# A change to a kernel

A Trainium2 kernel in raw Bass. Each change is traced through the code before it is run; then its result is given, and at the end why.

## The inputs

The reference program's inputs, by name, type and shape:

~~~text
x: float32 [1250, 768]
src: int32 [41250]
dst: int32 [41250]
edge_type_34: int32 [41250]
L0_gnn_norm_g: float32 [768]
L0_gnn_norm_b: float32 [768]
L0_gnn_W1: float32 [768, 768]
L0_gnn_a_src1: float32 [4, 192]
L0_gnn_a_dst1: float32 [4, 192]
L0_gnn_b1: float32 [768]
L0_gnn_W2: float32 [768, 192]
L0_gnn_a_src2: float32 [2, 96]
L0_gnn_a_dst2: float32 [2, 96]
L0_gnn_b2: float32 [192]
L0_gnn_Wu: float32 [960, 768]
L0_gnn_bu: float32 [768]
L1_gnn_W_rel: float32 [34, 768, 768]
L1_gnn_W_root: float32 [768, 768]
L1_gnn_b_rgcn: float32 [768]
L1_gnn_W_gcn: float32 [768, 768]
L1_gnn_b_gcn: float32 [768]
~~~

## The kernel

This version passes the check below. Parts that the changes do not touch are left out, as marked.

~~~python
from contextlib import ExitStack
import concourse.bass as bass
from concourse import mybir
ALU = mybir.AluOpType
ACT = mybir.ActivationFunctionType
AX = mybir.AxisListType
F32, F32R, F16, BF16, I32 = (mybir.dt.float32, mybir.dt.float32r, mybir.dt.float16,
                             mybir.dt.bfloat16, mybir.dt.int32)
ABSMAX = bass.bass_isa.ReduceOp.absmax
P = 128
def cdiv(a, b):
    return -(-a // b)
def program(nc, x, src, dst, etype, norm_g, norm_b, W1, a_src1, a_dst1, b1, W2, a_src2, a_dst2, b2,
            Wu, bu, W_rel, W_root, b_rgcn, W_gcn, b_gcn, out):
    N, D = x.shape
    E = src.shape[0]
    R = W_rel.shape[0]
    H1, C1 = a_src1.shape
    H2, C2 = a_src2.shape
    D2 = H2 * C2
    NT = cdiv(N, P)
    KT = D // P
    LAST = N - (NT - 1) * P
    EPS, SLOPE, BIG = 1e-5, 0.2, 1e30
    XBITS = 10
    XSCALE = float(1 << XBITS)
    def rows(n):
        return LAST if n == NT - 1 else P
    EP = max(p for p in range(1, P + 1) if E % p == 0)
    EC = E // EP
    UT = 4
    UE = UT * P
    UNITS = (E + NT * UE) // UE
    ET = UNITS * UT
    CW = N + R
    BANK = 512
    CBANKS = [(a, min(a + BANK, CW)) for a in range(0, CW, BANK)]
    NBANKS = [(a, min(a + BANK, N)) for a in range(0, N, BANK)]
    HALVES = 2
    CH = D // HALVES
    ctx = ExitStack()
    with ctx:
        def sb(name, shape, dt):
            return ctx.enter_context(nc.sbuf_tensor(name, shape, dt))
        def sem(name):
            return ctx.enter_context(nc.semaphore(name))
        bank = [ctx.enter_context(nc.psum_tensor(f"bank{i}", [P, BANK], F32)) for i in range(8)]
        A0 = 0
        B0 = A0 + NT * CW * 4
# ... lines 50 to 52 left out
        VSIZE = 22656
        arena = sb("arena", [P, (V0 + VSIZE) // 4], F32)
        def view(at, shape, dt=F32, parts=P):
            n = 1
            for s in shape:
                n *= s
            size = n * (2 if dt in (F16, BF16) else 4)
            assert at % 4 == 0 and size % 4 == 0 and at + size <= V0 + VSIZE, (at, size)
            v = arena[0:parts, at // 4:(at + size) // 4]
            if dt != F32:
                v = v.bitcast(dt)
            if len(shape) == 2:
                v = v.rearrange("p (a b) -> p a b", a=shape[0])
            elif len(shape) == 3:
                v = v.rearrange("p (a b c) -> p a b c", a=shape[0], b=shape[1])
            return v
# ... lines 69 to 73 left out
        src_s = sb("src_s", [P, ET], F32)
# ... lines 75 to 77 left out
        IDXB = 6
        idx_y = sb("idx_y", [P, ET + IDXB * UT], I32)
# ... lines 80 to 98 left out
        dinv = sb("dinv", [P, NT], F32)
        rel_inv = src_s[:, 0:NT * R].rearrange("p (b r) -> p b r", r=R)
        epsc = sb("epsc", [P, 1], F32)
        small = sb("small", [P, 8 * NT], F32)
        credit = sb("credit", [P, 8], F32)
        smalli = sb("smalli", [P, NT], I32)
        agg_oh = sb("agg_oh", [P, UT, P], F32R)
        agg_hi = sb("agg_hi", [P, UT, CH], F32R)
        agg_lo = sb("agg_lo", [P, UT, CH], F32R)
        wabs = sb("wabs", [P, 2], F32)
        wgm = sb("wgm", [P, 2], F32)
        wexp = sb("wexp", [P, 4], I32)
        wscale = sb("wscale", [P, 2], F32)
        winv = sb("winv", [P, 2], F32)
        y_dram = [nc.dram_tensor(f"y_half{q}", (R * N, CH), F32, kind="Internal").ap() for q in range(HALVES)]
        w_dram = nc.dram_tensor("rel_inv_dram", (NT * P * R, 1), F32, kind="Internal").ap()
        credit_dram = nc.dram_tensor("credit_dram", (4, 16), F32, kind="Internal").ap()
        x1_dram = nc.dram_tensor("x1_dram", (N, D), F32, kind="Internal").ap()
        ia = [A0]
        def ix(shape, dt=F32):
            n = 1
            for s in shape:
                n *= s
            v = view(ia[0], shape, dt, EP)
            ia[0] += n * 4
            return v
        src_i, dst_i, typ_i, tmp_i = (ix([EC], I32) for _ in range(4))
        one_f, two_f, dloc_f, dbk_f, lane_f, tile_f = (ix([EC]) for _ in range(6))
        ohb = ix([NT, EC])
        scan = ix([NT, EC])
        ones_e = ix([EC])
        oh_t = ohb[:, :, :].rearrange("p b c -> p (b c)").bitcast(F16)
        bu_f, bt_f = (view(ia[0] + 4 * k, [n]) for k, n in ((0, UNITS), (UNITS, ET)))
        assert ia[0] + 4 * (UNITS + ET) <= B0
        counts = view(A0, [NT, CW])
        countsf = view(A0, [NT * CW])
        out1 = view(A0, [NT, D])
        TILE = 5000
        wkA = A0 + NT * D * 4
        ring = [view(wkA + TILE * i, [N]) for i in range(4)]
        assert wkA + 4 * TILE <= B0
        h2 = view(A0, [NT, H2, C2 + 1])
        out2 = view(A0 + NT * H2 * (C2 + 1) * 4, [NT, D2])
        xnT = view(B0, [KT, N])
        cT = view(B0, [NT, N])
        xs = view(H0, [NT, D])
        h1a = view(H0, [NT, H1, C1 + 1])
# ... lines 146 to 150 left out
        NL = 15
        oh_l = view(V0, [NL, 2, P], F16)
        oh_t = oh_t[:, 0:NL * ET].rearrange("p (s t) -> p s t", s=NL)
        assert EC % NL == 0 and NL * 2 * P * 2 <= 12288
        CB = 2
        oh_s = view(V0, [CB * UT, CW], F16)
        oh_d = view(B0 + KT * N * 4, [CB * UT, P], F16)
        assert UNITS % CB == 0
        prod = [view(V0 + 12288 + i * D * 4, [D]) for i in range(2)]
        W2s = view(V0, [KT, D2 + 2 * H2])
# ... lines 161 to 172 left out
        XB = len(xt)
# ... lines 174 to 177 left out
        XH = view(H0, [KT, N], F16)
        XL = view(H0 + KT * N * 2, [KT, N], F16)
        WB = KT * CH * 4
# ... lines 181 to 189 left out
        HK = KT // HALVES
# ... lines 191 to 196 left out
        tail_oh = [view(afterV + 4 * D * 4 + i * P * 4, [P]) for i in range(2 * UT)]
        assert HK * N * 4 <= 2 * WB and NT * D * 4 <= M0 - H0 and afterV + 4 * D * 4 <= V0 + VSIZE
        assert A0 + 4 * WB + 8 * CH * 4 <= B0 and UT * CH * 4 == 2 * D * 4
        assert M0 + NT * D * 4 + UT * CH * 4 <= V0 + VSIZE and M0 + (KT + 1) * D * 4 + D * 4 <= V0 + VSIZE
        idx_loaded, w1_loaded, w2_loaded, vec_loaded = (sem(n) for n in (
            "idx_loaded", "w1_loaded", "w2_loaded", "vec_loaded"))
        XP = 2
# ... lines 204 to 208 left out
        var_ready = sem("var_ready")
        xn_ready = sem("xn_ready")
        w1a_ready = sem("w1a_ready")
        xnT_psum, xnT_ready = sem("xnT_psum"), sem("xnT_ready")
        s1_ready, s2_ready = sem("s1_ready"), sem("s2_ready")
        h_psum, h_ready = sem("h_psum"), sem("h_ready")
        part_tot, part_psum = sem("part_tot"), sem("part_psum")
        oh_ready, oh_one, oh_two, oh_free = (sem(n) for n in ("oh_ready", "oh_one", "oh_two", "oh_free"))
        sort_psum, sorted_ready = sem("sort_psum"), sem("sorted_ready")
        units_ready = sem("units_ready")
        cnt_oh = sem("cnt_oh")
        cnt_psum, cnt_copied = sem("cnt_psum"), sem("cnt_copied")
        counts_ready, mask_ready, h_ones = sem("counts_ready"), sem("mask_ready"), sem("h_ones")
        rel_inv_ready, rel_inv_stored = sem("rel_inv_ready"), sem("rel_inv_stored")
        deg_summed, deg_ready, deg_sqrt = sem("deg_summed"), sem("deg_ready"), sem("deg_sqrt")
        cT_psum, cT_ready = sem("cT_psum"), sem("cT_ready")
        row_loaded = sem("row_loaded")
        a2_loaded, w2a_ready = sem("a2_loaded"), sem("w2a_ready")
        class Gat:
            def __init__(g, name, H, C, s, s_ready, h, res, brow):
                g.s_ready = s_ready
                g.H, g.C, g.s, g.h, g.res, g.brow = H, C, s, h, res, brow
                g.per = BANK // (C + 1)
                g.banks = cdiv(NT, g.per)
                g.bc_psum, g.bc = sem(f"{name}_bc_psum"), sem(f"{name}_bc")
                g.max, g.lk, g.t, g.ex = sem(f"{name}_max"), sem(f"{name}_lk"), sem(f"{name}_t"), sem(f"{name}_ex")
                g.shift = sem(f"{name}_shift")
                g.turned = [0]
                g.p, g.pv, g.out = sem(f"{name}_p"), sem(f"{name}_pv"), sem(f"{name}_out")
            def acc(g, b, r, lo=0, hi=None):
                at = (b % g.per) * (g.C + 1)
                return bank[b // g.per][0:r, at + lo:at + (g.C + 1 if hi is None else hi)]
# ... lines 241 to 266 left out
            "wg_loaded", "scaled", "uT_psum", "uT_ready", "share_psum", "share_ready"))
        x1_added, rest_added = sem("x1_added"), sem("rest_added")
        x1_loaded = [sem("x1_loaded0"), sem("x1_loaded1")]
        gcn_psum, o_var, o_std, o_ready = sem("gcn_psum"), sem("o_var"), sem("o_std"), sem("o_ready")
        out_stored = [sem("out_stored0"), sem("out_stored1")]
        TLOW = 2048 // P
        LEVELS = cdiv(R, TLOW)
        HALF = LEVELS * N // 2
        assert LEVELS * N - HALF <= 2048 and HALF <= 2048 and (TLOW - 1) + TLOW * (HALF // N) < R
        SORT_PARTS = 11
        SORT_STEPS = EC // NL // SORT_PARTS
        H_BANK, HB = 3, 3
        H_EARLY = 2
        H_FIRST = NT
        H_ORDER = [(n, q) for q in range(HALVES) for n in range(NT)]
        assert SORT_PARTS * SORT_STEPS * NL == EC
        def h_with(m):
            left = NT * HALVES - H_FIRST
            return range(H_FIRST + left * m // SORT_PARTS, H_FIRST + left * (m + 1) // SORT_PARTS)
        PAIRS = R // 2
        STEPS = HALVES * (R + 1)
        RB = 5
        SUMS = 5
        YB = 4
        PER = cdiv(UNITS, 2 * (PAIRS - 2))
        AGG_PAIRS = UNITS // (2 * PER)
        SPLIT_AT = [1, 4, 7][:PER]
        UNIT_AT = [4, 7, 10][:PER]
        assert R % 2 == 0 and UNITS == AGG_PAIRS * 2 * PER and UNITS % 2 == 0 and AGG_PAIRS <= PAIRS - 2
        assert NT % RB == 0 and 2 * NT % YB == 0 and R * NT % YB == 0
        W_EARLY = NT - 3
        PARTS = NT // 2
        ROOT_AT = [1, 3, 5, 7]
        ROOTS = len(ROOT_AT)
        PART = 2 * ROOTS
        assert HALVES == 2 and NT % 2 == 0
        SUM_GROUPS = [(g, k) for g in range(len(NBANKS)) for k in range(HK)]
        UB = 3
        PIECES = []
# ... lines 306 to 319 left out
        REST = UNITS - PARTS * PART
        assert REST == 2 * len(PIECES)
        CHAIN = 5
        FREE = 2
        assert UT % FREE == 0
        assert UNITS % IDXB == 0 and 2 * PER % IDXB == 0 and PART * UT % len(tail_rows) == 0
        def step(q, i, j):
            return i * 2 + (q * R + j)
        def wuse(q, i, j):
            return i + (q * PAIRS + 1)
        def yslot(j, n):
            return (j * NT + n) % YB
        def yuse(q, i, j, n):
            return i * (2 * NT // YB) + (q * R * NT // YB + (j * NT + n) // YB)
        def unit(q, i, m, c):
            return i * m + (c + q * UNITS), c % 2, i * (m // 2) + (c // 2 + q * (UNITS // 2))
        def tail_slot(i, m, c, t):
            units = len(tail_rows) // UT
            assert m % units == 0 or isinstance(i, int)
            k = c % units * UT + t
            before = UNITS // 2 if k < 2 * UT else 0
            return k, (g_loaded + tail_loaded)[k], i * (m // units) + (c // units + before + 1)
        class Count:
            def __init__(self, s):
                self.s, self.n = s, 0
            def add(self, ins, k=1):
                self.n += k
                ins.then_inc(self.s, k)
                return self.n
        block = ctx.enter_context(nc.Block())
        @block.sync
        def _(sp):
            for i in range(NT // XP):
                a = i * XP
                if i < NT // XP - 1:
                    sp.dma_start(xs[:, a:a + XP, :], x[a * P:(a + XP) * P, :].rearrange("(n p) d -> p n d", p=P))\
                        .then_inc(x_loaded[i], 16)
                else:
                    for n in range(a, NT):
                        sp.dma_start(xs[0:rows(n), n, :], x[n * P:n * P + rows(n), :]).then_inc(x_loaded[i], 16)
            sp.dma_start(W1s[:, :, 0:D], W1.rearrange("(k p) o -> p k o", p=P)).then_inc(w1_loaded, 16)
            sp.dma_start(row_a[:, :], b1.partition_broadcast(P)).then_inc(row_loaded, 16)
            sp.wait_ge(counts_ready, 1)
            sp.dma_start(W2s[:, :, 0:D2], W2.rearrange("(k p) o -> p k o", p=P)).then_inc(w2_loaded, 16)
            for t, v in ((a_src2, a2s), (a_dst2, a2d)):
                sp.dma_start(v, t.rearrange("h c -> (h c)").partition_broadcast(P)).then_inc(a2_loaded, 16)
            sp.dma_start(b2row, b2.partition_broadcast(P)).then_inc(a2_loaded, 16)
            sp.wait_ge(rel_inv_ready, 1)
            sp.dma_start(w_dram.rearrange("(b p r) one -> p b (r one)", b=NT, p=P), rel_inv[:, :, :])\
                .then_inc(rel_inv_stored, 16)
            sp.wait_ge(gat1.out, H1 * gat1.banks)
            sp.dma_start(row_a[:, :], bu.partition_broadcast(P)).then_inc(row_loaded, 16)
# ... lines 372 to 376 left out
            def load(q, i, j):
                if q == HALVES:
                    v = W_root_v[:, :, j * CH:(j + 1) * CH]
                    sp.dma_start(w_raw[j], v).then_inc(w_loaded[j], 16)
                    return
                o = slice(q * CH, (q + 1) * CH)
                v = W_rel_v[:, bass.ds(i * 2 + j, 1), :, o].rearrange("p a k o -> p (a k) o")
                sp.dma_start(w_raw[j], v).then_inc(w_loaded[j], 16)
            sp.wait_ge(gat2.out, H2 * gat2.banks)
# ... lines 386 to 406 left out
            def store(q, i, j):
                for n in range(NT):
                    sp.wait_ge(r_copied, step(q, i, j) * NT + (n + 1 + RB))
                    sp.dma_start(y_dram[q][bass.ds((i * 2 + j) * N + n * P, rows(n)), :],
                                 ybuf[yslot(j, n)][0:rows(n), :]).then_inc(y_stored[yslot(j, n)], 16)
# ... lines 412 to 431 left out
            for i in range(2):
                sp.wait_ge(out_stored[i], 16 * len(range(i, NT, 2)))
        @block.gpsimd
        def _(pool):
            n = Count(pool_seq)
            nc.gpsimd.iota(iota_i, pattern=[[1, N]], base=0, channel_multiplier=0).then_inc(iota_ready, 1)
            nc.gpsimd.memset(ones[:, :], 1.0).then_inc(const_ready, 1)
            nc.gpsimd.memset(zeros[:, :], 0.0).then_inc(const_ready, 1)
            nc.gpsimd.memset(epsc[:, :], EPS).then_inc(const_ready, 1)
            nc.gpsimd.memset(s1[:, :, :], 0.0).then_inc(const_ready, 1)
            nc.gpsimd.memset(s2[:, :, :], 0.0).then_inc(const_ready, 1)
            n.add(nc.gpsimd.memset(ident[:, :], 0.0))
            n.add(nc.gpsimd.memset(tri[:, :], 1.0))
            pool.wait_ge(pool_seq, 2)
            nc.gpsimd.affine_select(out=ident[:, :], in_=ident[:, :], compare_op=ALU.not_equal, fill=1.0, base=0,
                                    pattern=[[-1, P]], channel_multiplier=1).then_inc(const_ready, 1)
            nc.gpsimd.affine_select(out=tri[:, :], in_=tri[:, :], compare_op=ALU.is_gt, fill=0.0, base=0,
                                    pattern=[[1, P]], channel_multiplier=-1).then_inc(const_ready, 1)
            pool.wait_ge(xnT_psum, len(NBANKS) * KT)
            nc.gpsimd.memset(h1a[:, :, :, C1:C1 + 1], 1.0).then_inc(h_ones, 1)
            pool.wait_ge(o1T_psum, len(NBANKS) * KT)
            nc.gpsimd.memset(h2[:, :, :, C2:C2 + 1], 1.0).then_inc(h_ones, 1)
            def largest(q, i, j):
                c = slice(j, j + 1)
                pool.wait_ge(w_max, step(q, i, j) + 1)
                pool.nop(nofuse=True)
                nc.gpsimd.partition_all_reduce(wgm[:, c], wabs[:, c], P, ABSMAX).then_inc(w_gmax, 1)
            def weigh(u):
                nc.gpsimd.tensor_copy(idx_now[:, 0, :], idx_w[:, bass.ds(u * UT, UT)]).then_inc(idx_copied, 1)
                pool.wait_ge(idx_copied, u + 1)
                pool.nop(nofuse=True)
                for t in range(UT):
                    nc.gpsimd.indirect_dma_start(
                        out=w_now[:, t:t + 1], out_offset=None, in_=w_dram,
                        in_offset=bass.IndirectOffsetOnAxis(ap=idx_now[:, 0, t:t + 1], axis=0)).then_inc(w_loaded_now[t], 16)
                for t in range(UT):
                    pool.wait_ge(w_loaded_now[t], (u + 1) * 16)
                nc.gpsimd.tensor_copy(w_s[:, bass.ds(u * UT, UT)], w_now[:, :]).then_inc(edge_w, 1)
                pool.wait_ge(edge_w, u + 1)
            def gather(q, i, m, c):
                V, place, _ = unit(q, i, m, c)
                pool.wait_ge(idx_next, V + 1)
                for t in range(UT):
                    if t % FREE == 0:
                        pool.wait_ge(e_lo, V * UT + (t + FREE))
                        pool.nop(nofuse=True)
                    nc.gpsimd.indirect_dma_start(
                        out=graw[place * UT + t], out_offset=None, in_=y_dram[q],
                        in_offset=bass.IndirectOffsetOnAxis(ap=idx_now[:, c % IDXB, t:t + 1], axis=0))\
                        .then_inc(g_loaded[place * UT + t], 16)
            def tail_gather(i, m, c):
                V = i * m + (c + (HALVES - 1) * UNITS)
                pool.wait_ge(idx_next, V + 1)
                for t in range(UT):
                    if t % FREE == 0:
                        pool.wait_ge(e_sum, V * UT + (t + FREE + UT - len(tail_rows)))
                        pool.nop(nofuse=True)
                    k, loaded, _ = tail_slot(i, m, c, t)
                    nc.gpsimd.indirect_dma_start(
                        out=tail_rows[k], out_offset=None, in_=y_dram[HALVES - 1],
                        in_offset=bass.IndirectOffsetOnAxis(ap=idx_now[:, c % IDXB, t:t + 1], axis=0)).then_inc(loaded, 16)
            def stored(q):
                for i in range(YB):
                    pool.wait_ge(y_stored[i], 16 * ((q + 1) * R * NT // YB + 1))
            largest(0, 0, 0)
            largest(0, 0, 1)
            for q in range(HALVES):
                if q:
                    stored(q - 1)
                else:
                    pool.wait_ge(rel_inv_stored, 16)
                with pool.Fori(0, AGG_PAIRS) as i:
                    for j in range(2):
# ... lines 505 to 515 left out
            stored(HALVES - 1)
            pool.wait_ge(e_lo, UNITS * UT + 2 * UT)
            with pool.Fori(0, UNITS // (2 * IDXB)) as i:
                for c in range(2 * IDXB):
                    tail_gather(i, 2 * IDXB, c)
            for c in range(UNITS // (2 * IDXB) * 2 * IDXB, UNITS):
                tail_gather(0, UNITS, c)
            pool.wait_ge(row_loaded, 48)
            for n in range(NT):
                r = rows(n)
                pool.wait_ge(x1_loaded[n % 2], 16 * (n // 2 + 1))
                pool.wait_ge(share_ready, n + 1)
                nc.gpsimd.tensor_tensor(share[0:r, n, :], share[0:r, n, :], x1t[n % 2][0:r, :], ALU.add).then_inc(x1_added, 1)
                pool.wait_ge(x1_added, n + 1)
                nc.gpsimd.tensor_tensor(share[0:r, n, :], share[0:r, n, :], row_a[0:r, :], ALU.add).then_inc(rest_added, 1)
        @block.scalar
        def _(act):
            for t, v in ((dst, dst_i), (etype, typ_i), (src, src_i)):
                act.dma_start(v, t.rearrange("(p c) -> p c", p=EP)).then_inc(idx_loaded, 16)
            col = lambda v: v.rearrange("(k p) -> p k", p=P)
            with nc.allow_non_contiguous_dma(reason="short vectors, a few hundred elements"):
# ... lines 537 to 552 left out
            def h_copy(i):
                n, q = H_ORDER[i]
                r = rows(n)
                act.wait_ge(h_psum, i + 1)
                if q == HALVES - 1:
                    nc.scalar.copy(s1[0:r, n, :], bank[H_BANK + i % HB][0:r, CH:CH + 2 * H1]).then_inc(s1_ready, 1)
                nc.scalar.copy(h1a[0:r, n, q * hh:(q + 1) * hh, 0:C1],
                               bank[H_BANK + i % HB][0:r, 0:CH].rearrange("p (h c) -> p h c", h=hh)).then_inc(h_ready, 1)
            for i in range(H_FIRST):
                h_copy(i)
            for m in range(SORT_PARTS):
                with act.Fori(m * SORT_STEPS, (m + 1) * SORT_STEPS) as i:
                    for k in range(NL):
# ... lines 566 to 568 left out
                        nc.scalar.activation(oh_l[0:EP, k, 1, :], oh_l[0:EP, k, 0, :], ACT.Copy,
                                             scale=two_f[:, at]).then_inc(oh_two, 1)
                if m:
                    for i in h_with(m - 1):
# ... lines 573 to 577 left out
            def count_copy(i, c):
                b = act.value_load(unit_bucket[0:1, bass.ds(i * CB + c, 1)], min_val=0, max_val=NT - 1)
                for j, (lo, hi) in enumerate(CBANKS):
                    act.wait_ge(cnt_psum, i * (CB * len(CBANKS)) + ((c + CB) * len(CBANKS) + j + 1))
                    nc.scalar.copy(countsf[:, bass.ds(b * CW + lo, hi - lo)],
                                   bank[j][:, 0:hi - lo]).then_inc(cnt_copied, 1)
# ... lines 584 to 586 left out
            def spread_copy(g, i, dst):
                act.wait_ge(g.bc_psum, i + 1)
                for j, (a, b) in enumerate(NBANKS):
                    ins = nc.scalar.copy(dst[:, a:b], bank[5 + j][:, 0:b - a])
                ins.then_inc(g.bc, 1)
# ... lines 592 to 603 left out
                def leaky(i):
                    h, c = divmod(i, NT)
                    r = rows(c)
                    if c == 0:
                        act.wait_ge(g.bc, g.H + 2 * h + 1)
                    if i >= 4:
                        act.wait_ge(g.pv, i - 3)
                    nc.scalar.activation(ring[i % 4][0:r, :], bc1[0:r, :], ACT.Identity,
                                         bias=mx[0:r, c, h:h + 1]).then_inc(g.lk, 1)
# ... lines 613 to 649 left out
            def high(q, i, j):
                c = j
                act.wait_ge(w_scaled, step(q, i, j) + 1)
                nc.scalar.activation(w_hi[c], w_raw[c], ACT.Copy, scale=wscale[:, c:c + 1]).then_inc(w_hi_ready, 1)
            def x1_high(n):
                r = rows(n)
                act.wait_ge(x1T_psum, n + 1)
                for j in range(2):
                    k0, k1 = (0, 4) if j == 0 else (4, KT)
                    ins = nc.scalar.activation(XH[:, k0:k1, n * P:n * P + r],
                                               bank[6 + j][:, 0:(k1 - k0) * P].rearrange("p (k n) -> p k n", n=P)[:, :, 0:r],
                                               ACT.Copy, scale=XSCALE)
                ins.then_inc(x1_hi, 1)
            def x_copy(n):
                r = rows(n)
                act.wait_ge(xT_psum, n + 1)
                if n >= 2:
                    act.wait_ge(y_psum, n - 1)
                for j in range(2):
                    k0, k1 = (0, 4) if j == 0 else (4, KT)
                    ins = nc.scalar.copy(xT[n % 2][:, k0:k1, 0:r],
                                         bank[j][:, 0:(k1 - k0) * P].rearrange("p (k n) -> p k n", n=P)[:, :, 0:r])
                ins.then_inc(xT_ready, 1)
# ... lines 673 to 684 left out
            def edge_high(q, i, m, c):
                V, place, uses = unit(q, i, m, c)
                for t in range(UT):
                    act.wait_ge(g_loaded[place * UT + t], (uses + 1) * 16)
                    act.wait_ge(e_sum, V * UT + t + 1)
                    nc.scalar.activation(agg_hi[:, t, :], graw[place * UT + t], ACT.Copy,
                                         scale=w_s[:, bass.ds((i * m + c) * UT + t, 1)]).then_inc(e_hi, 1)
                next_index(i * m + (c + IDXB), c)
            def next_index(u, c):
                nc.scalar.copy(idx_now[:, c % IDXB, :], idx_y[:, bass.ds(u * UT, UT)]).then_inc(idx_next, 1)
            def copy_out(q, i, j, n):
                c = j
                r = rows(n)
                act.wait_ge(r_psum, step(q, i, j) * NT + n + 1)
                to = ybuf[yslot(j, n)][0:r, :]
                act.wait_ge(y_stored[yslot(j, n)], (yuse(q, i, j, n) + 1) * 16)
                nc.scalar.activation(to, bank[n % RB][0:r, 0:CH], ACT.Copy, scale=winv[0:r, c:c + 1]).then_inc(r_copied, 1)
            def one_step(q, i, j, edges):
                for n in range(NT):
                    if edges and n in SPLIT_AT:
                        edge_high(q - 1, i, 2 * PER, j * PER + SPLIT_AT.index(n))
                    copy_out(q, i, j, n)
# ... lines 707 to 727 left out
            def sums_out(q, j):
                g, k = SUM_GROUPS[j]
                a, b = NBANKS[g]
                act.wait_ge(uT_psum, q * len(SUM_GROUPS) + j + 1)
                nc.scalar.copy(uT[:, k, a:b], bank[j % UB][:, 0:b - a]).then_inc(uT_ready, 1)
            def share_out(n):
                r = rows(n)
                act.wait_ge(share_psum, n + 1)
                for q in range(HALVES):
                    ins = nc.scalar.activation(share[0:r, n, q * CH:(q + 1) * CH], bank[3 + q][0:r, 0:CH], ACT.Copy,
                                               scale=dinv[0:r, n:n + 1])
                ins.then_inc(share_ready, 1)
            def piece_out(m):
                kind, j, cs = PIECES[m]
                if kind == "share":
                    share_out(j)
                elif cs[-1] == NT - 1:
                    sums_out(0, j)
            def tail_index(i, m, c):
                act.wait_ge(e_sum, i * (m * UT) + ((HALVES - 1) * UNITS + c + 2) * UT)
                next_index(i * m + (c + IDXB), c)
# ... lines 749 to 765 left out
        def _(dve):
            seq = Count(dve_seq)
            def after(ins):
                dve.wait_ge(dve_seq, seq.add(ins))
# ... lines 770 to 792 left out
            for k in range(NT):
                after(nc.vector.tensor_scalar(ohb[:, k, :], dbk_f, float(k), None, ALU.is_equal))
                after(nc.vector.tensor_tensor_scan(scan[:, k, :], ones_e, ohb[:, k, :], 0.0, ALU.mult, ALU.add))
            tot = small[0:EP, 0:NT]
            nc.vector.tensor_copy(tot, scan[:, :, EC - 1]).then_inc(part_tot, 1)
            after(nc.vector.tensor_scalar(tmp_i, typ_i, TLOW - 1, None, ALU.bitwise_and))
            after(nc.vector.scalar_tensor_tensor(one_f, tmp_i, float(P), dloc_f, ALU.mult, ALU.add))
            after(nc.vector.tensor_scalar(tmp_i, typ_i, TLOW.bit_length() - 1, None, ALU.arith_shift_right))
            after(nc.vector.scalar_tensor_tensor(two_f, tmp_i, float(N), src_i, ALU.mult, ALU.add))
            after(nc.vector.tensor_scalar(two_f, two_f, float(-HALF), None, ALU.add))
            after(nc.vector.reciprocal(dloc_f, one_f))
            after(nc.vector.tensor_tensor(two_f, two_f, dloc_f, ALU.mult))
            dve.wait_ge(part_psum, 1)
            fcnt, uend, ustart, base = (small[:, i * NT:(i + 1) * NT] for i in range(1, 5))
            after(nc.vector.tensor_scalar(smalli[:, :], bank[6][:, NT:2 * NT], float(UE - 1), None, ALU.add))
            after(nc.vector.tensor_scalar(smalli[:, :], smalli[:, :], UE.bit_length() - 1, None, ALU.arith_shift_right))
            after(nc.vector.tensor_scalar(fcnt, smalli[:, :], 1.0, None, ALU.max))
            after(nc.vector.tensor_tensor_scan(uend, ones[:, 0:NT], fcnt, 0.0, ALU.mult, ALU.add))
            after(nc.vector.tensor_tensor(ustart, uend, fcnt, ALU.subtract))
            after(nc.vector.tensor_scalar(base, ustart, float(UE), -1.0, ALU.mult, ALU.add))
            after(nc.vector.tensor_tensor(base[0:EP], base[0:EP], bank[6][0:EP, 0:NT], ALU.add))
            for k in range(NT):
                after(nc.vector.scalar_tensor_tensor(scan[:, k, :], scan[:, k, :], base[0:EP, k:k + 1], ohb[:, k, :],
                                                     ALU.add, ALU.mult))
                if k:
                    after(nc.vector.tensor_tensor(scan[:, 0, :], scan[:, 0, :], scan[:, k, :], ALU.add))
            after(nc.vector.tensor_copy(dst_i, scan[:, 0, :]))
            after(nc.vector.tensor_scalar(tmp_i, dst_i, P - 1, None, ALU.bitwise_and))
            after(nc.vector.tensor_copy(lane_f, tmp_i))
            after(nc.vector.tensor_scalar(tmp_i, dst_i, 7, None, ALU.arith_shift_right))
            after(nc.vector.tensor_copy(tile_f, tmp_i))
            after(nc.vector.tensor_scalar(bu_f, iota[:, 0:UNITS], uend[:, 0:1], None, ALU.is_ge))
            for k in range(1, NT - 1):
                after(nc.vector.scalar_tensor_tensor(bu_f, iota[:, 0:UNITS], uend[:, k:k + 1], bu_f, ALU.is_ge, ALU.add))
            after(nc.vector.tensor_copy(bt_f.rearrange("p (u t) -> p u t", t=UT),
                                        bu_f.unsqueeze(2).broadcast_to([P, UNITS, UT])))
            nc.vector.tensor_copy(unit_bucket[:, :], bu_f).then_inc(units_ready, 1)
            dve.wait_ge(w1_loaded, 16)
            dve.wait_ge(vec_loaded, 64)
            w1a_done = []
            for k in range(KT):
                for j, a in enumerate((a1s, a1d)):
                    if len(w1a_done) >= 2:
                        dve.wait_ge(dve_seq, w1a_done[-2])
                    for h in range(H1):
                        o = slice(h * C1, (h + 1) * C1)
                        ins = nc.vector.tensor_tensor_reduce(prod[j][:, o], W1s[:, k, o], a[:, o], 1.0, 0.0, ALU.mult, ALU.add,
                                                             W1s[:, k, D + j * H1 + h:D + j * H1 + h + 1])
                    w1a_done.append(seq.add(ins))
            dve.wait_ge(dve_seq, w1a_done[-1])
            nc.vector.memset(prod[0][:, 0:1], 0.0).then_inc(w1a_ready, 1)
            with dve.Fori(0, EC // NL) as i:
                for k in range(NL):
                    c = i * NL + k
                    at = bass.ds(c, 1)
                    dve.wait_ge(oh_free, c + 1)
                    nc.vector.tensor_scalar(oh_l[0:EP, k, 0, :], iota[0:EP, 0:P], lane_f[:, at], one_f[:, at],
                                            ALU.is_equal, ALU.mult).then_inc(oh_one, 1)
                    nc.vector.tensor_scalar(oh_t[0:EP, k, :], iota[0:EP, 0:ET], tile_f[:, at], None,
                                            ALU.is_equal).then_inc(oh_ready, 1)
            dve.wait_ge(sort_psum, 1)
            first, second, whole = bank[0][:, 0:ET], bank[1][:, 0:ET], idx_y[:, 0:ET]
            after(nc.vector.tensor_scalar(whole, first, -1.0, None, ALU.add))
            after(nc.vector.tensor_scalar(idx_w[:, :], whole, P - 1, None, ALU.bitwise_and))
            after(nc.vector.tensor_tensor(dst_s[:, :], whole, idx_w[:, :], ALU.min))
            after(nc.vector.tensor_scalar(whole, whole, 7, TLOW - 1, ALU.arith_shift_right, ALU.bitwise_and))
            after(nc.vector.tensor_scalar(typ_s[:, :], second, float(N - HALF), None, ALU.is_ge))
            for k in range(2, LEVELS):
                after(nc.vector.scalar_tensor_tensor(typ_s[:, :], second, float(k * N - HALF), typ_s[:, :], ALU.is_ge, ALU.add))
            after(nc.vector.scalar_tensor_tensor(src_s[:, :], typ_s[:, :], float(-N), second, ALU.mult, ALU.add))
            after(nc.vector.tensor_scalar(src_s[:, :], src_s[:, :], float(HALF), None, ALU.add))
            nc.vector.scalar_tensor_tensor(typ_s[:, :], typ_s[:, :], float(TLOW), whole, ALU.mult, ALU.add)\
                .then_inc(sorted_ready, 1)
            dve.wait_ge(sorted_ready, 1)
            nc.vector.scalar_tensor_tensor(idx_y[:, 0:ET], typ_s[:, :], float(N), src_s[:, :], ALU.mult, ALU.add)
            nc.vector.scalar_tensor_tensor(idx_y[:, ET:ET + IDXB * UT], typ_s[:, 0:IDXB * UT], float(N),
                                           src_s[:, 0:IDXB * UT], ALU.mult, ALU.add)
            after(nc.vector.scalar_tensor_tensor(bt_f, bt_f, float(P), dst_s[:, :], ALU.mult, ALU.add))
            after(nc.vector.scalar_tensor_tensor(bt_f, bt_f, float(R), typ_s[:, :], ALU.mult, ALU.add))
            after(nc.vector.tensor_scalar(idx_w[:, :], bt_f, 0.0, None, ALU.max))
            with dve.Fori(0, UNITS // CB) as i:
                for j in range(CB):
                    u = i * CB + j
                    dve.wait_ge(cnt_psum, u * len(CBANKS) + len(CBANKS))
                    nc.vector.tensor_tensor(oh_s[:, j * UT:(j + 1) * UT, N:CW],
                                            iota[:, 0:R].unsqueeze(1).broadcast_to([P, UT, R]),
                                            typ_s[:, bass.ds(u * UT, UT)].unsqueeze(2).broadcast_to([P, UT, R]),
                                            ALU.is_equal)
                    for t in range(UT):
                        at = bass.ds(u * UT + t, 1)
                        s = j * UT + t
                        nc.vector.tensor_scalar(oh_d[:, s, :], iota[:, 0:P], dst_s[:, at], None, ALU.is_equal)
# ... lines 885 to 900 left out
            def rsqrt(r, sq, v):
                after(nc.vector.reciprocal(r, sq))
                after(nc.vector.tensor_tensor(v, v, r, ALU.mult))
                after(nc.vector.tensor_tensor(v, v, r, ALU.mult))
                after(nc.vector.tensor_scalar(v, v, -0.5, 1.5, ALU.mult, ALU.add))
                after(nc.vector.tensor_tensor(r, r, v, ALU.mult))
# ... lines 907 to 929 left out
                def minus(i):
                    h, c = divmod(i, NT)
                    r = rows(c)
                    if c == 0:
                        dve.wait_ge(g.bc, g.H + 2 * h + 2)
                    dve.wait_ge(g.lk, i + 1)
                    nc.vector.scalar_tensor_tensor(ring[i % 4][0:r, :], bcL[0:r, :], g.s[0:r, c, h:h + 1],
                                                   ring[i % 4][0:r, :], ALU.add, ALU.max).then_inc(g.t, 1)
# ... lines 938 to 1004 left out
            def low(q, i, j):
                c, m = j, step(q, i, j)
                nc.vector.tensor_scalar(winv[:, c:c + 1].bitcast(I32), wexp[:, 2 * c + 1:2 * c + 2], 23, None,
                                        ALU.logical_shift_left).then_inc(w_chain, 1)
                dve.wait_ge(w_chain, (m + 1) * CHAIN)
                dve.wait_ge(w_hi_ready, m + 1)
                nc.vector.scalar_tensor_tensor(w_lo[c], w_raw[c], wscale[:, c:c + 1], w_hi[c],
                                               ALU.mult, ALU.subtract).then_inc(w_lo_ready, 1)
            dve.wait_ge(row_loaded, 32)
            def x1_low(n):
                r = rows(n)
                dve.wait_ge(x1_hi, n + 1)
                for j in range(2):
                    k0, k1 = (0, 4) if j == 0 else (4, KT)
                    ins = nc.vector.scalar_tensor_tensor(
                        XL[:, k0:k1, n * P:n * P + r],
                        bank[6 + j][:, 0:(k1 - k0) * P].rearrange("p (k n) -> p k n", n=P)[:, :, 0:r], XSCALE,
                        XH[:, k0:k1, n * P:n * P + r], ALU.mult, ALU.subtract)
                ins.then_inc(x1_lo, 1)
            def layernorm(y, r, n, sem_var, sem_std, done_):
                nc.vector.bn_stats(stats[0:r, n, 0:6], y[0:r, 0:D // 2])
                after(nc.vector.bn_stats(stats[0:r, n, 6:12], y[0:r, D // 2:D]))
                after(nc.vector.bn_aggr(mv[0:r, n, :], stats[0:r, n, :]))
                c = slice(n, n + 1)
                nc.vector.tensor_scalar(rstd[0:r, c], mv[0:r, n, 1:2], EPS, None, ALU.add).then_inc(sem_var, 1)
                dve.wait_ge(sem_std, n + 1)
                rsqrt(small[0:r, c], sd[0:r, c], rstd[0:r, c])
                nc.vector.tensor_scalar(y[0:r, :], y[0:r, :], mv[0:r, n, 0:1], small[0:r, c],
                                        ALU.subtract, ALU.mult).then_inc(done_, 1)
# ... lines 1034 to 1053 left out
            def edge_low(q, i, m, c):
                V, place, _ = unit(q, i, m, c)
                for t in range(UT):
                    at = bass.ds((i * m + c) * UT + t, 1)
                    dve.wait_ge(e_sum, V * UT + t + 1)
                    nc.vector.tensor_scalar(agg_oh[:, t, :], iota[:, 0:P], dst_s[:, at], None, ALU.is_equal)
                    dve.wait_ge(e_hi, V * UT + (t + 1 + 2 * UT))
                    nc.vector.scalar_tensor_tensor(agg_lo[:, t, :], graw[place * UT + t], w_s[:, at],
                                                   agg_hi[:, t, :].bitcast(F32), ALU.mult, ALU.subtract).then_inc(e_lo, 1)
            def tail_onehot(i, m, c):
                V, place, _ = unit(HALVES - 1, i, m, c)
                for t in range(UT):
                    at = bass.ds((i * m + c) * UT + t, 1)
                    dve.wait_ge(e_sum, V * UT + (t + 1 + UT - 2 * UT))
                    nc.vector.tensor_scalar(tail_oh[place * UT + t], iota[:, 0:P], dst_s[:, at], w_s[:, at],
                                            ALU.is_equal, ALU.mult).then_inc(e_oh, 1)
            def edge_add(q, i, m, c, roots=0):
                V, place, _ = unit(q, i, m, c)
                b = dve.value_load(unit_bucket[0:1, bass.ds(i * m + c, 1)], min_val=0, max_val=NT - 1)
                o = bass.ds(b * D + q * CH, CH)
                dve.wait_ge(e_sum, V * UT + 2 * UT)
                dve.wait_ge(e_added, V + 2)
                dve.wait_ge(root_added, roots + ROOTS)
                nc.vector.tensor_tensor(hs_flat[:, o], hs_flat[:, o], bank[SUMS + place][:, 0:CH], ALU.add).then_inc(e_added, 1)
            nc.vector.memset(credit[:, 4:5], 0.0).then_inc(e_lo, 2 * UT)
            nc.vector.memset(credit[:, 5:6], 0.0).then_inc(e_added, 2)
# ... lines 1080 to 1116 left out
            def last_part(i):
                q = HALVES - 1
                for c in range(PART):
                    tail_onehot(i, PART, c + 1)
                    edge_add(q, i, PART, c, i * ROOTS + sum(at <= c for at in ROOT_AT))
                    if c + 1 in ROOT_AT:
                        root_add(i, ROOT_AT.index(c + 1))
# ... lines 1124 to 1157 left out
        def _(pe):
# ... lines 1159 to 1171 left out
            def h_product(i):
                n, q = H_ORDER[i]
                r = rows(n)
                if i >= HB:
                    pe.wait_ge(h_ready, i - HB + 1)
                o = slice(q * CH, (q + 1) * CH + (2 * H1 if q == HALVES - 1 else 0))
                for k in range(KT):
                    ins = nc.tensor.matmul(bank[H_BANK + i % HB][0:r, 0:o.stop - o.start], xnT[:, k, n * P:n * P + r],
                                           W1s[:, k, o], start=(k == 0), stop=(k == KT - 1))
                ins.then_inc(h_psum, 1)
            for f in range(2):
                ins = nc.tensor.matmul(bank[f][:, 0:ET], zeros[:, :], iota[:, 0:ET], start=True, stop=True)
            ins.then_inc(oh_free, NL)
            pe.wait_ge(w1_loaded, 16)
            for i in range(H_EARLY):
# ... lines 1187 to 1189 left out
            nc.tensor.matmul(bank[6][:, NT:2 * NT], ones[0:EP, :], small[0:EP, 0:NT], start=True,
                             stop=True).then_inc(part_psum, 1)
            for i in range(H_EARLY, H_FIRST):
                h_product(i)
            for m in range(SORT_PARTS):
# ... lines 1195 to 1205 left out
                for i in h_with(m):
                    h_product(i)
            nc.tensor.matmul(bank[6][:, 0:8], zeros[:, :], iota[:, 0:8], start=True, stop=True).then_inc(sort_psum, 1)
            pe.wait_ge(h_ready, NT * HALVES)
            pe.wait_ge(sorted_ready, 1)
# ... lines 1211 to 1280 left out
            def degrees(h):
                for n in range(NT * h // H1, NT * (h + 1) // H1):
                    r = rows(n)
                    for c in range(NT):
                        rc = rows(c)
                        ins = nc.tensor.matmul(bank[0][0:r, n:n + 1], cT[0:rc, c, n * P:n * P + r], ones[0:rc, 0:1],
                                               start=(c == 0), stop=(c == NT - 1))
                if h == H1 - 1:
                    ins.then_inc(deg_summed, 1)
                    pe.wait_ge(deg_ready, 1)
# ... lines 1291 to 1326 left out
            def x1_turn(n):
                r = rows(n)
                pe.wait_ge(x1_ready, n + 1)
                if n:
                    pe.wait_ge(x1_lo, n)
                for k in range(KT):
                    ins = nc.tensor.transpose(bank[6 + k // 4][:, (k % 4) * P:(k % 4) * P + r],
                                              yt[n % 2][0:r, k * P:(k + 1) * P], ident[0:r, 0:r])
                ins.then_inc(x1T_psum, 1)
            def x_turn(n):
                r = rows(n)
                pe.wait_ge(xt_loaded[n % XB], 16 * (n // XB + 1))
                for k in range(KT):
                    ins = nc.tensor.transpose(bank[k // 4][:, (k % 4) * P:(k % 4) * P + r],
                                              xt[n % XB][0:r, k * P:(k + 1) * P], ident[0:r, 0:r])
                ins.then_inc(xT_psum, 1)
# ... lines 1343 to 1363 left out
            def edge_sum(q, i, m, c):
                V, place, _ = unit(q, i, m, c)
                acc = bank[SUMS + place][:, 0:CH]
                pe.wait_ge(e_added, V + 1)
                for t in range(UT):
                    pe.wait_ge(e_lo, V * UT + (t + 1 + 2 * UT))
                    nc.tensor.matmul(acc, agg_oh[:, t, :], agg_hi[:, t, :], start=(t == 0), stop=False)
                    nc.tensor.matmul(acc, agg_oh[:, t, :], agg_lo[:, t, :], start=False, stop=(t == UT - 1))\
                        .then_inc(e_sum, 1)
            def tail_sum(i, m, c):
                V, place, _ = unit(HALVES - 1, i, m, c)
                acc = bank[SUMS + place][:, 0:CH]
                pe.wait_ge(e_added, V + 1)
                for t in range(UT):
                    k, loaded, uses = tail_slot(i, m, c, t)
                    pe.wait_ge(e_oh, (i * m + c) * UT + (t + 1))
                    pe.wait_ge(loaded, uses * 16)
                    nc.tensor.matmul(acc, tail_oh[place * UT + t], tail_rows[k], start=(t == 0), stop=(t == UT - 1))\
                        .then_inc(e_sum, 1)
            def product(n, c, acc):
                at = slice(n * P, n * P + rows(n)) if isinstance(n, int) else n
                for k in range(KT):
                    xh, xl = XH[:, k, at], XL[:, k, at]
                    nc.tensor.matmul(acc, xh, w_hi[c][:, k, :], start=(k == 0), stop=False)
                    nc.tensor.matmul(acc, xh, w_lo[c][:, k, :], start=False, stop=False)
                    ins = nc.tensor.matmul(acc, xl, w_hi[c][:, k, :], start=False, stop=(k == KT - 1))
                return ins
            def one_step(q, i, j, edges):
                pe.wait_ge(w_lo_ready, step(q, i, j) + 1)
                for n in range(NT):
                    if edges and n in UNIT_AT:
                        edge_sum(q - 1, i, 2 * PER, j * PER + UNIT_AT.index(n))
                    pe.wait_ge(r_copied, step(q, i, j) * NT + (n + 1))
                    product(n, j, bank[n % RB][0:rows(n), 0:CH]).then_inc(r_psum, 1)
                if edges and NT in UNIT_AT:
                    edge_sum(q - 1, i, 2 * PER, j * PER + UNIT_AT.index(NT))
# ... lines 1400 to 1410 left out
            def last_part(i):
                for c in range(PART):
                    if c in ROOT_AT:
                        k = ROOT_AT.index(c)
                        pe.wait_ge(root_added, i * ROOTS + (k + 1))
                        n, r = i * 2 + k // 2, P
                        if isinstance(i, int):
                            r, at = rows(n), n
                        else:
                            at = bass.ds(n * P, P)
                        product(at, k % 2, bank[k][0:r, 0:CH]).then_inc(root_psum, 1)
                    tail_sum(i, PART, c)
# ... lines 1423 to 1441 left out
            def times_wg(q, n, first_bank):
                r = rows(n)
                for o in range(HALVES):
                    for k in range(HK):
                        ins = nc.tensor.matmul(bank[first_bank + o][0:r, 0:CH], uT[:, k, n * P:n * P + r],
                                               Wg[:, q * HK + k, o * CH:(o + 1) * CH], start=(k == 0), stop=(k == HK - 1))
                return ins
# ... lines 1449 to 1471 left out
_INS = ['x', 'src', 'dst', 'edge_type_34', 'L0_gnn_norm_g', 'L0_gnn_norm_b', 'L0_gnn_W1', 'L0_gnn_a_src1',
        'L0_gnn_a_dst1', 'L0_gnn_b1', 'L0_gnn_W2', 'L0_gnn_a_src2', 'L0_gnn_a_dst2', 'L0_gnn_b2', 'L0_gnn_Wu',
        'L0_gnn_bu', 'L1_gnn_W_rel', 'L1_gnn_W_root', 'L1_gnn_b_rgcn', 'L1_gnn_W_gcn', 'L1_gnn_b_gcn']
_OUTS = [((1250, 768), 'float32')]
def kernel(**inputs):
# ... lines 1477 to 1482 left out
    for name in _INS:
        a = _np.ascontiguousarray(inputs[name])
        arrays[f"in_{name}_dram"] = a
        args.append(nc.dram_tensor(f"in_{name}_dram", a.shape, _mybir.dt.from_np(a.dtype), kind="ExternalInput").ap())
    for i, (shape, dtype) in enumerate(_OUTS):
        dt = _mybir.dt.from_np(_np.dtype(dtype))
        args.append(nc.dram_tensor(f"out_{i}_dram", shape, dt, kind="ExternalOutput").ap())
# ... lines 1490 to 1494 left out
~~~

## The check

Each version is built for the chip and then run in the instruction-level simulator with its race detector on. The run must end, and the outputs must be finite and agree with the reference within bounds. A version can fail by a data race, a semaphore race, a deadlock, NaN or inf, wrong values, a read of memory that it has not written, or a refusal by the build. The simulator fills memory that was never written with NaN and refuses most reads of bytes that still belong to an earlier tile.

## Change 1, to the kernel above

~~~diff
--- before.py
+++ after.py
@@ -112,6 +112,7 @@
         winv = sb("winv", [P, 2], F32)
         y_dram = [nc.dram_tensor(f"y_half{q}", (R * N, CH), F32, kind="Internal").ap() for q in range(HALVES)]
         w_dram = nc.dram_tensor("rel_inv_dram", (NT * P * R, 1), F32, kind="Internal").ap()
+        placed_dram = nc.dram_tensor("placed_dram", (P * ET, 2), F32, kind="Internal").ap()
         credit_dram = nc.dram_tensor("credit_dram", (4, 16), F32, kind="Internal").ap()
         x1_dram = nc.dram_tensor("x1_dram", (N, D), F32, kind="Internal").ap()
         ia = [A0]
@@ -129,7 +130,12 @@
         ones_e = ix([EC])
         oh_t = ohb[:, :, :].rearrange("p b c -> p (b c)").bitcast(F16)
         bu_f, bt_f = (view(ia[0] + 4 * k, [n]) for k, n in ((0, UNITS), (UNITS, ET)))
-        assert ia[0] + 4 * (UNITS + ET) <= B0
+        SCAT = 75
+        scatV = ia[0] + 4 * (UNITS + ET)
+        pay = view(scatV, [SCAT, 2], F32, EP)
+        place = view(scatV + SCAT * 8, [SCAT], I32, EP)
+        placed = view(scatV + SCAT * 12, [ET, 2])
+        assert scatV + SCAT * 12 + ET * 8 <= B0
         counts = view(A0, [NT, CW])
         countsf = view(A0, [NT * CW])
         out1 = view(A0, [NT, D])
@@ -215,6 +221,7 @@
         part_tot, part_psum = sem("part_tot"), sem("part_psum")
         oh_ready, oh_one, oh_two, oh_free = (sem(n) for n in ("oh_ready", "oh_one", "oh_two", "oh_free"))
         sort_psum, sorted_ready = sem("sort_psum"), sem("sorted_ready")
+        scat_moved, scat_ready = sem("scat_moved"), sem("scat_ready")
         units_ready = sem("units_ready")
         cnt_oh = sem("cnt_oh")
         cnt_psum, cnt_copied = sem("cnt_psum"), sem("cnt_copied")
@@ -273,13 +280,13 @@
         LEVELS = cdiv(R, TLOW)
         HALF = LEVELS * N // 2
         assert LEVELS * N - HALF <= 2048 and HALF <= 2048 and (TLOW - 1) + TLOW * (HALF // N) < R
-        SORT_PARTS = 11
-        SORT_STEPS = EC // NL // SORT_PARTS
+        SORT_STEPS = 1
+        SORT_PARTS = (EC - SCAT) // NL // SORT_STEPS
         H_BANK, HB = 3, 3
         H_EARLY = 2
         H_FIRST = NT
         H_ORDER = [(n, q) for q in range(HALVES) for n in range(NT)]
-        assert SORT_PARTS * SORT_STEPS * NL == EC
+        assert SORT_PARTS * SORT_STEPS * NL == EC - SCAT
         def h_with(m):
             left = NT * HALVES - H_FIRST
             return range(H_FIRST + left * m // SORT_PARTS, H_FIRST + left * (m + 1) // SORT_PARTS)
@@ -359,6 +366,12 @@
                         sp.dma_start(xs[0:rows(n), n, :], x[n * P:n * P + rows(n), :]).then_inc(x_loaded[i], 16)
             sp.dma_start(W1s[:, :, 0:D], W1.rearrange("(k p) o -> p k o", p=P)).then_inc(w1_loaded, 16)
             sp.dma_start(row_a[:, :], b1.partition_broadcast(P)).then_inc(row_loaded, 16)
+            sp.wait_ge(scat_ready, 1)
+            sp.dma_start(placed_dram.rearrange("(p t) k -> p (t k)", p=P), placed.rearrange("p t k -> p (t k)"))\
+                .then_inc(scat_moved, 16)
+            sp.wait_ge(scat_moved, 16 * (SCAT + 1))
+            sp.dma_start(placed.rearrange("p t k -> p (t k)"), placed_dram.rearrange("(p t) k -> p (t k)", p=P))\
+                .then_inc(scat_moved, 16)
             sp.wait_ge(counts_ready, 1)
             sp.dma_start(W2s[:, :, 0:D2], W2.rearrange("(k p) o -> p k o", p=P)).then_inc(w2_loaded, 16)
             for t, v in ((a_src2, a2s), (a_dst2, a2d)):
@@ -447,8 +460,16 @@
                                     pattern=[[-1, P]], channel_multiplier=1).then_inc(const_ready, 1)
             nc.gpsimd.affine_select(out=tri[:, :], in_=tri[:, :], compare_op=ALU.is_gt, fill=0.0, base=0,
                                     pattern=[[1, P]], channel_multiplier=-1).then_inc(const_ready, 1)
+            nc.gpsimd.memset(placed, 0.0).then_inc(scat_ready, 1)
             pool.wait_ge(xnT_psum, len(NBANKS) * KT)
             nc.gpsimd.memset(h1a[:, :, :, C1:C1 + 1], 1.0).then_inc(h_ones, 1)
+            pool.wait_ge(scat_moved, 16)
+            pool.wait_ge(scat_ready, 2)
+            pool.nop(nofuse=True)
+            for c in range(SCAT):
+                nc.gpsimd.indirect_dma_start(
+                    out=placed_dram, out_offset=bass.IndirectOffsetOnAxis(ap=place[:, c:c + 1], axis=0),
+                    in_=pay[:, c, :], in_offset=None).then_inc(scat_moved, 16)
             pool.wait_ge(o1T_psum, len(NBANKS) * KT)
             nc.gpsimd.memset(h2[:, :, :, C2:C2 + 1], 1.0).then_inc(h_ones, 1)
             def largest(q, i, j):
@@ -800,6 +821,8 @@
             after(nc.vector.tensor_scalar(tmp_i, typ_i, TLOW.bit_length() - 1, None, ALU.arith_shift_right))
             after(nc.vector.scalar_tensor_tensor(two_f, tmp_i, float(N), src_i, ALU.mult, ALU.add))
             after(nc.vector.tensor_scalar(two_f, two_f, float(-HALF), None, ALU.add))
+            nc.vector.tensor_copy(pay[:, :, 0], one_f[:, EC - SCAT:EC])
+            nc.vector.tensor_copy(pay[:, :, 1], two_f[:, EC - SCAT:EC])
             after(nc.vector.reciprocal(dloc_f, one_f))
             after(nc.vector.tensor_tensor(two_f, two_f, dloc_f, ALU.mult))
             dve.wait_ge(part_psum, 1)
@@ -821,6 +844,8 @@
             after(nc.vector.tensor_copy(lane_f, tmp_i))
             after(nc.vector.tensor_scalar(tmp_i, dst_i, 7, None, ALU.arith_shift_right))
             after(nc.vector.tensor_copy(tile_f, tmp_i))
+            nc.vector.scalar_tensor_tensor(place, lane_f[:, EC - SCAT:EC], float(ET), tile_f[:, EC - SCAT:EC],
+                                           ALU.mult, ALU.add).then_inc(scat_ready, 1)
             after(nc.vector.tensor_scalar(bu_f, iota[:, 0:UNITS], uend[:, 0:1], None, ALU.is_ge))
             for k in range(1, NT - 1):
                 after(nc.vector.scalar_tensor_tensor(bu_f, iota[:, 0:UNITS], uend[:, k:k + 1], bu_f, ALU.is_ge, ALU.add))
@@ -841,7 +866,7 @@
                     w1a_done.append(seq.add(ins))
             dve.wait_ge(dve_seq, w1a_done[-1])
             nc.vector.memset(prod[0][:, 0:1], 0.0).then_inc(w1a_ready, 1)
-            with dve.Fori(0, EC // NL) as i:
+            with dve.Fori(0, (EC - SCAT) // NL) as i:
                 for k in range(NL):
                     c = i * NL + k
                     at = bass.ds(c, 1)
@@ -851,8 +876,10 @@
                     nc.vector.tensor_scalar(oh_t[0:EP, k, :], iota[0:EP, 0:ET], tile_f[:, at], None,
                                             ALU.is_equal).then_inc(oh_ready, 1)
             dve.wait_ge(sort_psum, 1)
-            first, second, whole = bank[0][:, 0:ET], bank[1][:, 0:ET], idx_y[:, 0:ET]
-            after(nc.vector.tensor_scalar(whole, first, -1.0, None, ALU.add))
+            dve.wait_ge(scat_moved, 16 * (SCAT + 2))
+            second, whole = src_s[:, :], idx_y[:, 0:ET]
+            after(nc.vector.scalar_tensor_tensor(whole, bank[0][:, 0:ET], -1.0, placed[:, :, 0], ALU.add, ALU.add))
+            after(nc.vector.tensor_tensor(second, bank[1][:, 0:ET], placed[:, :, 1], ALU.add))
             after(nc.vector.tensor_scalar(idx_w[:, :], whole, P - 1, None, ALU.bitwise_and))
             after(nc.vector.tensor_tensor(dst_s[:, :], whole, idx_w[:, :], ALU.min))
             after(nc.vector.tensor_scalar(whole, whole, 7, TLOW - 1, ALU.arith_shift_right, ALU.bitwise_and))
~~~

### Trace

1. The hunks, in order.
- A DRAM tensor `placed_dram`, (P*ET, 2) F32.
- Arena views `pay`, `place`, `placed` after `bt_f`, with a new assert.
- Semaphores `scat_moved` and `scat_ready`.
- `SORT_STEPS = 1` and `SORT_PARTS = (EC - SCAT) // NL`.
- SP: wait `scat_ready` 1, store `placed`, wait `scat_moved` 16*76, load `placed`.
- Pool: memset of `placed` incrementing `scat_ready`, then after two waits 75 indirect scatters.
- DVE: two copies into `pay`; `place` written, incrementing `scat_ready`; a shorter one-hot loop; a new combination of banks 0 and 1 with `placed`.

2. Sizes. N = 1250, D = 768, NT = 10, KT = 6. With R = 34, CW = 1284. The assertions on UNITS, PER and EC are met by EC = 330, EP = 125, E = 41250: UNITS = 46370 // 512 = 90, ET = 360, PER = 3. The `ix` views take 31 * 330 * 4 = 40920 bytes, `bu_f` and `bt_f` take 1800, which gives 42720. `pay` and `place` take 900 and `placed` takes 2880, so the end is 46500. B0 is 10 * 1284 * 4 = 51360. The assert holds with 4860 bytes over.

3. Is a later tenant of that space writing too early? `counts` spans A0 to B0, so it covers `placed`. `count_copy` waits on `cnt_psum`. The one-hots for those counts are produced by DVE after it has read `placed`, and PE waits `sorted_ready` beforehand. The load of `placed` is itself awaited by DVE at 16*77. The later tenants come behind the reader.

4. Sort loop counts. (330 - 75) / 15 = 17 parts of one step, so the assert gives 255 = 255. DVE runs `Fori(0, 17)` with 15 columns each, c = 0, a middle c = 127, and c = 254 at the end. ACT runs `Fori(m, m+1)` for m = 0..16. `h_with(m)` gives 10*m//17 steps: part 0 is empty, part 1 has one product, part 16 has the last. `h_product(i)` waits for copy i-3; products come at most one per part, and ACT copies part m-1's after its own part m. No cycle there in the printed lines. PE's inner loop is left out.

5. Are the values right? Before, `one_f` sums into bank 0 and one*(two/one) into bank 1. `pay[:, :, 0]` takes `one_f` and `pay[:, :, 1]` takes `two_f` before it is multiplied by the reciprocal, so the unscaled second value. `place` is lane * ET + tile, and `placed_dram` is read as "(p t) k", so row lane*360 + tile lands at partition lane, column tile. An empty slot gives 0 - 1 + 0 = -1, as before. A scattered slot gives 0 - 1 + one. `second` becomes `src_s`, read in place by the later operations with waits from `after`. Each operation reads just one PSUM tensor. The values agree.

6. Are the `pay` copies ordered? `one_f` and `two_f` are each completed by `after` before them. The later overwrite of `two_f` comes behind the copy on the same engine, and an `after` wait stands between. The `pay` writes precede the DVE instruction that increments `scat_ready`; the Trainium skill says the VectorE queue is strict FIFO. Pool reaches its scatters only at `scat_ready` 2.

7. `scat_moved`. The store gives 16. Pool waits 16, and at that time nothing else can have incremented it, since the scatters follow that wait and the load follows 16*76. Then 75 scatters give 16*76 = 1216 in all; SP waits for the full sum, so partial engine completions of several DMAs cannot satisfy it early. The load gives 1232 = 16*77, DVE's threshold. The Trainium skill's warning about DMAs sharing a semaphore concerns intermediate thresholds; here each wait is for the sum of everything issued so far. That counter is sound.

8. Scatters against each other: do two of the 75 write the same row? Positions of distinct edges are distinct by the sort, so the rows are unique across and within DMAs. The names overlap only as the whole tensor `placed_dram`; actual rows are disjoint. How the detector treats an indirect destination is not shown, so nothing rests on it.

9. `scat_ready`. Two increments exist. Pool: `nc.gpsimd.memset(placed, 0.0).then_inc(scat_ready, 1)`. DVE: `scalar_tensor_tensor(place, ...).then_inc(scat_ready, 1)`. SP waits `sp.wait_ge(scat_ready, 1)` and then reads `placed` for the store. Can DVE's increment be the one that meets 1? It needs something that orders DVE's `place` after Pool's memset completes.

10. Candidates for that order. DVE before `place` waits for `part_psum` from PE, whose matmuls read `ones`, `small` and earlier constants. The constants are announced by `const_ready`, and the last of these increments is on the `affine_select` of `tri`, which precedes the `placed` memset in Pool's queue. `iota_ready` and `pool_seq` are also incremented before it. After the memset, Pool's next signal is `h_ones`, raised only after `xnT_psum`; its printed purpose is the ones column of `h1a` for the GAT, not the sort. The next Pool signals are the scatters, which themselves wait for `scat_ready` 2. SP's store, which depends on the wait in question, signals only `scat_moved`, which DVE awaits after the sort. So no printed wait puts the memset before DVE's increment.

11. Consequence. If DVE's increment comes first, `scat_ready` is 1 with the memset still in flight, SP passes and stores `placed` while Pool may be writing it: stale or unwritten bytes go to DRAM. In practice the memset is issued early and would usually finish long before, but that is timing rather than order. The Trainium skill says engines run in parallel and synchronise only through semaphores. Two engines' unordered increments can both meet a wait at 1, which is a semaphore race by the check's own definition. Pool's wait at 2 needs both and is sound.

12. Remaining places. No deadlock: SP's new waits depend on Pool's memset, then on scatters that need `xnT_psum` and DVE's `place`, none of which need SP's later loads. DVE's `scat_moved` wait comes after those. Scatter operands are SBUF and DRAM, I32 indices on the Pool queue, which is legal for indirect DMA.

13. Weighing. The arithmetic, space, `scat_moved` counts and progress close. The one opening is `scat_ready`: a threshold of 1 met by either Pool or DVE. The data race on `placed` is its consequence, so the semaphore race should be met first. The forecast is C; a residual doubt is that a left-out DVE wait might order the two increments.

Verdict before the run: it fails with a semaphore race (chance of passing: 22 in 100).

### Result

The version failed with a semaphore race.

~~~text
SemaphoreRace: DVE (I-4560) increments semaphore 132:scat_ready from 1 to 2 and is not ordered after SP (I-61)'s wait for it >= 1, which can be met by Pool (I-751) (incremented it to 1) and also by this update: on hardware the wait may pass after either.
~~~

## Trying a fix

Steps 9 to 11 found this: SP (I-61) waits `scat_ready` >= 1, met by Pool (I-751)'s memset or DVE (I-4560)'s `place` write. DVE must come after Pool's increment; a DVE wait just before `place` supplies that and keeps Pool's threshold of 2.

~~~diff
--- before.py
+++ after.py
@@ -845,4 +845,5 @@
             after(nc.vector.tensor_scalar(tmp_i, dst_i, 7, None, ALU.arith_shift_right))
             after(nc.vector.tensor_copy(tile_f, tmp_i))
+            dve.wait_ge(scat_ready, 1)
             nc.vector.scalar_tensor_tensor(place, lane_f[:, EC - SCAT:EC], float(ET), tile_f[:, EC - SCAT:EC],
                                            ALU.mult, ALU.add).then_inc(scat_ready, 1)
~~~

Only Pool can now bring `scat_ready` to 1, and DVE's increment to 2 is ordered after the one that SP's wait counted. Pool's memset needs only `pool_seq` 2 before it, so the new DVE wait closes no cycle. No count or space changes. The main risk is a hidden fault: the detector may object to 75 unordered scatters into `placed_dram`, whose rows should be disjoint. That leaves passing more likely than not. Chance of passing: 76 in 100.

The patched version stopped with an error in the simulator.

~~~text
RuntimeError: Attempt to update semaphore #131 scat_moved in software dma but it must start at 0 and instead its value is 16
~~~

### A second try, on top of the first

The first fault is gone: the semaphore race is not reported, and another fault that it hid now shows. The message says that a software DMA tried to update `scat_moved`, semaphore #131, which must start at 0 but holds 16. That 16 is the completion of SP's store of `placed`, a hardware DMA. Pool waits for exactly that 16 and only then issues the first scatter, a software DMA, with `.then_inc(scat_moved, 16)`. So the change's shared counter guarantees the refusal, and step 7 checked only its sums. A repair must give the scatters a semaphore that nothing else increments. SP then waits for 16 * 75 = 1200 on it before the load. The store and load leave `scat_moved` at 32, so DVE's threshold becomes 16 * 2. No other printed semaphore that the change adds mixes the two kinds.

~~~diff
--- before.py
+++ after.py
@@ -223,4 +223,5 @@
         sort_psum, sorted_ready = sem("sort_psum"), sem("sorted_ready")
         scat_moved, scat_ready = sem("scat_moved"), sem("scat_ready")
+        scat_sent = sem("scat_sent")
         units_ready = sem("units_ready")
         cnt_oh = sem("cnt_oh")
@@ -370,5 +371,5 @@
             sp.dma_start(placed_dram.rearrange("(p t) k -> p (t k)", p=P), placed.rearrange("p t k -> p (t k)"))\
                 .then_inc(scat_moved, 16)
-            sp.wait_ge(scat_moved, 16 * (SCAT + 1))
+            sp.wait_ge(scat_sent, 16 * SCAT)
             sp.dma_start(placed.rearrange("p t k -> p (t k)"), placed_dram.rearrange("(p t) k -> p (t k)", p=P))\
                 .then_inc(scat_moved, 16)
@@ -470,5 +471,5 @@
                 nc.gpsimd.indirect_dma_start(
                     out=placed_dram, out_offset=bass.IndirectOffsetOnAxis(ap=place[:, c:c + 1], axis=0),
-                    in_=pay[:, c, :], in_offset=None).then_inc(scat_moved, 16)
+                    in_=pay[:, c, :], in_offset=None).then_inc(scat_sent, 16)
             pool.wait_ge(o1T_psum, len(NBANKS) * KT)
             nc.gpsimd.memset(h2[:, :, :, C2:C2 + 1], 1.0).then_inc(h_ones, 1)
@@ -878,5 +879,5 @@
                                             ALU.is_equal).then_inc(oh_ready, 1)
             dve.wait_ge(sort_psum, 1)
-            dve.wait_ge(scat_moved, 16 * (SCAT + 2))
+            dve.wait_ge(scat_moved, 16 * 2)
             second, whole = src_s[:, :], idx_y[:, 0:ET]
             after(nc.vector.scalar_tensor_tensor(whole, bank[0][:, 0:ET], -1.0, placed[:, :, 0], ALU.add, ALU.add))
~~~

`scat_sent` is 0 at the first scatter and reaches 1200 only when all 75 have landed. The load follows that wait, so its increment of `scat_moved` comes after Pool's wait for 16, and DVE's 32 needs both transfers. One more semaphore must fit among the 256 on the core, of which some are reserved. The simulator stopped at the first scatter, so the detector's view of scatters into `placed_dram` and the values read back are still untested; that holds the chance down. Chance of passing: 72 in 100.

The patched version passed the check.

The pass confirms both patches together: the DVE wait removes the `scat_ready` race, and `scat_sent` removes the refusal (the patched version was not run on a chip). They cure both faults; the DVE wait gives up running `place` alongside the memset. "DVE must come after" is too strong: a semaphore of its own for the memset would also do. "checked only its sums" is false: step 7 also argued the order of increments. "that nothing else increments" goes beyond the message, which speaks only of the value that the first software DMA finds.

## Why change 1 failed

A wait for at least a count is safe from an increment that it did not count and that could meet it instead only when that increment is ordered after the wait or after the increments that it counted. The first message applies this test. Nothing guarded these lines before the change, because neither `placed` nor its two semaphores existed.

The second rule is that a software DMA's semaphore must be 0 at its first use. It comes from the second message. The sum of the increments can be right and the rule still broken.

A chip is exposed to the race: a memset that ends late would put unzeroed bytes into the sorted values. Whether that timing occurs is not run; the memset is early in Pool's queue.

The trace in hindsight. Steps 9 and 10 decided the first fault, and they hold. Step 7's "That counter is sound" does not: its sums and order are right, but it did not ask what value the first scatter would find. So step 13 was mistaken in calling `scat_ready` the one opening.

Step 11's "by the check's own definition" is unsupported: the check only names a semaphore race, and it is the message that gives the test.

Step 2's R and E are printed among the inputs' shapes, and EC and EP follow from E. Step 10's link from PE to `const_ready`, step 12's progress argument and parts of steps 3 and 4 rest on left-out lines. The first message settles step 13's residual doubt: no hidden wait orders DVE's increment in a way that makes SP's wait safe.

Step 11's data race on `placed` is the same fault's consequence, and the patched version closes it by having DVE's increment follow the memset. Step 8's doubt about indirect destinations closes for the checker only: the 75 scatters stay unordered among themselves and the patched version passed.

To carry over. When a semaphore is raised by more than one source and some wait needs fewer than all of the increments, check that each increment which the wait does not count is ordered behind that wait or behind the increments that it counts. Otherwise add a wait that gives this order, or give each source its own semaphore. Check also that a semaphore raised by software DMAs is 0 when the first of them is issued.
